# A change to a kernel

A Trainium2 kernel in raw Bass. Each change is traced through the code before it is run; then its result is given, and at the end why.

## The inputs

From the reference program:

~~~python
kernel_name = 'mk_decoder_preln_d1_seqx_r4_4c4cb6'
~~~

The reference program's inputs, by name, type and shape:

~~~text
x: float32 [4, 512, 512]
ctx_2048: float32 [4, 64, 512]
itok_Sx4_0_63: int32 [512, 4]
L0_attn_Wq: float32 [512, 1536]
L0_attn_Wk: float32 [512, 1536]
L0_attn_Wv: float32 [512, 3072]
L0_attn_conv_q: float32 [1536, 4]
L0_attn_conv_k: float32 [1536, 4]
L0_attn_conv_v: float32 [3072, 4]
L0_attn_Wb: float32 [512, 16]
L0_attn_Wa: float32 [512, 16]
L0_attn_A_log: float32 [16]
L0_attn_dt_bias: float32 [16]
L0_attn_Wg: float32 [512, 3072]
L0_attn_norm_weight: float32 [192]
L0_attn_Wo: float32 [3072, 512]
L0_xattn_desc_router: float32 [64, 512]
L0_xattn_W_q: float32 [512, 512]
L0_xattn_b_q: float32 [512]
L0_ffn_gate_w: float32 [2048, 512]
L0_ffn_gate_b: float32 [2048]
L0_ffn_val_w: float32 [2048, 512]
L0_ffn_val_b: float32 [2048]
L0_ffn_out_w: float32 [512, 2048]
L0_ffn_out_b: float32 [512]
~~~

## The kernel

This version passes the check below. Parts that the changes do not touch are left out, as marked.

~~~python
from contextlib import ExitStack
import numpy as np
import concourse.bass as bass
from concourse import mybir
P = 128
F32 = mybir.dt.float32
F16 = mybir.dt.float16
BF16 = mybir.dt.bfloat16
I32 = mybir.dt.int32
U32 = mybir.dt.uint32
ALU = mybir.AluOpType
ACT = mybir.ActivationFunctionType
AXX = mybir.AxisListType.X
ds = bass.ds
B, T, D = 4, 512, 512
H, DK, DV = 16, 96, 192
KC = D // P
NT = B * T // P
CH = T // P
HB = P // 2
LV = 6
QKV = 2 * DK + DV
NS = H * CH
FF = 4 * D
# ... lines 25 to 28 left out
LN_EPS, EPS = 1e-5, 1e-6
# ... lines 30 to 32 left out
N_W, N_C = 3, 16
N_J = N_W * N_C
TERN = N_J // 2 + 1
G_, BETA, EG, NEG = range(4)
# ... lines 37 to 39 left out
C_U, C_GT, C_ID = 0, P, 2 * P
# ... lines 41 to 44 left out
C_ALL = C_MK + 3
C_B = 16
# ... lines 47 to 50 left out
I_STRIDE = C_B * HB + C_B
# ... lines 52 to 67 left out
def over(ap, axis, n):
    a = ap.unsqueeze(axis)
    shape = list(a.shape)
    shape[axis] = n
    return a.broadcast_to(shape)
# ... lines 73 to 76 left out
def stage_norm_and_scalars(nc, io, keep):
    x_sb, hhi, hlo, sc, dec, cst, bank, M, cb = (keep[k] for k in ("x", "hhi", "hlo", "sc", "dec", "cst", "bank", "M", "cb"))
    with ExitStack() as ctx:
        def sb(name, shape, dt=F32):
            return ctx.enter_context(nc.sbuf_tensor("n_" + name, shape, dt))
        def sem(name):
            return ctx.enter_context(nc.semaphore("n_" + name))
# ... lines 84 to 119 left out
        stat = sem("stat")
# ... lines 121 to 296 left out
        self.p, self.pm = u % 2, (u + 1) % 2
# ... lines 298 to 300 left out
        self.project, self.turn, self.recur, self.output = project, turn, recur, output
# ... lines 302 to 310 left out
def stage_delta_rule(nc, io, keep):
    x_sb, hhi, hlo, sc, dec, cst, bank, gam, tern_in, tern_out, smv = (keep[k] for k in ("x", "hhi", "hlo", "sc", "dec", "cst", "bank", "gam", "tern", "tern_out", "smv"))
    with ExitStack() as ctx:
        def sb(name, shape, dt=F32):
            return ctx.enter_context(nc.sbuf_tensor("d_" + name, shape, dt))
        def sem(name):
            return ctx.enter_context(nc.semaphore("d_" + name))
        st = sb("st", [P, KC * DV + 2 * D])
# ... lines 319 to 329 left out
        yv = [sb(f"yv{q}", [P, 2, B, P]) for q in range(2)]
# ... lines 331 to 334 left out
        nsse = sb("nsse", [P, B])
        nrec = sb("nrec", [P, B])
        Dn = sb("Dn", [P, B])
# ... lines 338 to 357 left out
        X = sb("X", [P, B, HB])
        XT = sb("XT", [P, B, P])
        S = sb("S", [DK, B, DV])
        Q = sb("Q", [P, B, DV])
        Dl = sb("Dl", [P, B, DV])
        K2 = sb("K2", [P, B, DK])
        thg = sb("thg", [P, 2 * DV])
        gate = sb("gate", [P, B, DV])
# ... lines 366 to 372 stand in the diff
        ohl = sb("ohl", [P, B, 3, P], F16)
        onT = sb("onT", [P, 3, B, P], F16)
        idh = sb("idh", [P, P], F16)
        fw = sb("fw", [P, D])
        ft = sb("ft", [P, D], BF16)
        fsum = sb("fsum", [P, N_W, N_C])
        fall = sb("fall", [P, N_W])
        rgam = sb("rgam", [P, N_W])
        nround = sb("nround", [P, 1])
        ring = nc.dram_tensor("lt_blocks", (N_BLOCK * R_STRIDE,), F32).ap()
        img = [nc.dram_tensor(f"x_blocks{q}", (N_BLOCK * I_STRIDE,), F32).ap() for q in range(2)]
# ... lines 384 to 395 stand in the diff
        U = cst[:, C_U:C_U + P]
        held = keep["held"]
        def hold(eng, sem, value):
            eng.wait_ge(sem, value)
            if not isinstance(value, int):
                eng.sem_inc(held[str(eng.engine)], 1)
        def past(eng, name, value):
            if not isinstance(value, int):
                if eng.engine == nc.vector.engine:
                    eng.wait_ge(s[name], value)
                else:
                    hold(eng, s[name], value)
            elif value > 0:
                eng.wait_ge(s[name], value)
        @block.sync
        def _(sp):
            def load_a(h):
# ... lines 413 to 415 left out
                for name, at, w, lo, n in (("Wq", Q_AT, DK, 0, DK), ("Wv", V_AT, DV, 0, VM), ("Wk", K_AT, DK, 0, DK),
                                           ("Wv", VE_AT, DV, VM, DV - VM)):
                    src = io["L0_attn_" + name].rearrange("(k p) n -> p k n", p=P)
                    sp.dma_start(st_a[:, :, at:at + n], src[:, :, ds(h * w + lo, n)]).then_inc(s["st_a_in"], 16)
            nwt = io["L0_attn_norm_weight"].rearrange("(p one) -> p one", one=1)
            sp.dma_start(nw[:, 0:1], nwt[0:P]).then_inc(s["par_in"], 16)
            for h in range(2):
                sp.dma_start(nw[h * HB:(h + 1) * HB, 1:2], nwt[P:DV]).then_inc(s["par_in"], 16)
            cq, ck, cv = (io["L0_attn_conv_" + n].rearrange("(h c) k -> c h k", h=H) for n in "qkv")
            v0, v1 = P - DK, 2 * P - DK
            sp.dma_start(cw[0:DK, :, 0, :], cq).then_inc(s["par_in"], 16)
            sp.dma_start(cw[DK:P, :, 0, :], cv[0:v0]).then_inc(s["par_in"], 16)
            sp.dma_start(cw[:, :, 1, :], cv[v0:v1]).then_inc(s["par_in"], 16)
            sp.dma_start(cw[0:DK, :, 2, :], ck).then_inc(s["par_in"], 16)
            sp.dma_start(cw[DK:P, :, 2, :], cv[v1:DV]).then_inc(s["par_in"], 16)
            load_a(0)
            load_a(1)
            def load_go(k):
                hold(sp, s["wa_ready"], min(k + 2, H) if isinstance(k, int) else k + 2)
                sp.dma_start(st_g, io["L0_attn_Wg"].rearrange("(k p) n -> p k n", p=P)[:, :, ds(k * DV, DV)]).then_inc(s["st_g_in"], 16)
# ... lines 436 to 438 left out
            rows = ring.rearrange("(b x) -> b x", b=B)[:, 0:P * P].rearrange("b (p e) -> p b e", p=P)
# ... lines 440 to 462 left out
            def scatter(st):
# ... lines 464 to 471 left out
                for h in range(2):
                    hf, at = slice(h * HB, (h + 1) * HB), h * (HB // C_B) * I_STRIDE
# ... lines 474 to 492 left out
            sp.dma_start(XTb[:, :], io["cst"][0:N_BLOCK, C_IB:C_HOST]).then_inc(s["block_in"], 16)
# ... lines 494 to 496 left out
        def _(pool):
            def prepare():
# ... lines 499 to 502 left out
                nc.gpsimd.tensor_tensor(Y16[:, :, :, :, :].rearrange("p b u w e -> p b (u w e)"), over(ident[:, 0:HB], 1, B),
                                        over(ident[:, HB:P], 1, B), ALU.add).then_inc(s["const_ready"], 1)
                nc.gpsimd.tensor_copy(idh[:, :], ident).then_inc(s["const_ready"], 1)
                hold(pool, s["par_in"], 16 * 8)
                nc.gpsimd.tensor_scalar(cw[:, :, :, :], cw[:, :, :, :], 0.5 / SHW, None, ALU.mult).then_inc(s["const_ready"], 1)
                nc.gpsimd.tensor_scalar(nw[:, :], nw[:, :], SW, None, ALU.mult).then_inc(s["const_ready"], 1)
                nc.gpsimd.memset(nround[:, :], -ROUND).then_inc(s["const_ready"], 1)
            def exponents(n):
                past(pool, "dif_done", n)
# ... lines 512 to 518 stand in the diff
                past(pool, "E_ready", m + 1)
                hold(pool, s["kappa_done"], 4 * m + 2)
                past(pool, "PT_ready", m - 1)
                nc.gpsimd.tensor_tensor(Em[q][:, :, :], E[:, :, :], UB[:, :, :], ALU.mult).then_inc(s["Em_ready"], 1)
                past(pool, "V_ready", m)
                nc.gpsimd.tensor_tensor(kinv[:, :], sse[:, :], phalf[:, :], ALU.pow).then_inc(s["kappa_done"], 1)
            def values(m, q):
                hold(pool, s["kappa_done"], 4 * m + 3)
                past(pool, "tok_read", B * m + B)
                past(pool, "d_done", 2 * m - 2)
                for at, lo, hi in ((V_AT, 0, VM), (VE_AT, VM, DV)):
                    last = nc.gpsimd.tensor_tensor(V[q][:, :, lo:hi], tok[q][:, :, at:at + hi - lo], over(kinv[:, :], 2, hi - lo), ALU.mult)
                last.then_inc(s["V_ready"], 1)
            def step(st):
                n, m, c = st.n, st.n + 1, st.c
                if st.output:
                    past(pool, "ssq_done", B * n)
                    nc.gpsimd.tensor_scalar(ms[:, :], sso[:, :], NORM / DV, None, ALU.mult).then_inc(s["r_ready"], 1)
                    past(pool, "r_ready", 3 * n - 2)
                    nc.gpsimd.tensor_tensor(ms[:, :], ms[:, :], epsq[st.pm][:, :], ALU.add).then_inc(s["r_ready"], 1)
# ... lines 539 to 550 left out
                if st.turn:
# ... lines 552 to 557 left out
                    nc.gpsimd.tensor_scalar(epsq[st.pm][:, :], ss[:, :], EPS, EPS * DK * NORM, ALU.add, ALU.mult).then_inc(s["kappa_done"], 1)
# ... lines 559 to 563 left out
        def _(pe):
# ... lines 565 to 579 left out
                if part == parts - 1:
                    last.then_inc(s["proj_done"], 1)
            def to_tokens(st, i):
# ... lines 583 to 590 stand in the diff
                last.then_inc(s["tok_done"], 1)
            def exponent_sums(st):
                m = st.n + 1
                past(pe, "Gm_ready", m + 1)
                past(pe, "E_ready", m)
                past(pe, "O_ready", 2 * st.n)
                nc.tensor.matmul(bank[5][:, :], cst[:, C_GT:C_GT + P], Gm[:, :, :].rearrange("p b t -> p (b t)"),
# ... lines 598 to 612 stand in the diff
                    last = nc.tensor.matmul(bank[6][:, i * P:(i + 1) * P], key[:, i, :], key[:, i, :], start=True, stop=True)
                last.then_inc(s["key_done"], 1)
# ... lines 615 to 620 stand in the diff
                last.then_inc(s["qk_done"], 1)
            half = (slice(0, HB), slice(HB, P))
            lev = bank[3]
# ... lines 624 to 627 left out
            def y_16(st):
                hold(pe, s["X_loaded"], 64 * st.n + 64)
# ... lines 630 to 680 left out
            def pair_of(st, done, pair, at, lhsT, rhs, rows=P, product=True):
                if not product:
                    pe.sem_inc(s[done], 1)
                    return
                for i in range(2):
                    e = 2 * pair + i
                    last = nc.tensor.matmul(bank[at][0:rows, i * DV:(i + 1) * DV], lhsT(e), rhs(e), start=True, stop=True)
                last.then_inc(s[done], 1)
            def turn_output(st, part):
                n = st.n
                past(pe, "low_ready", n)
                if part == 0 and st.turn:
                    past(pe, "LT_ready", B * n + 2 * B)
                if part == 1 and st.recur:
                    past(pe, "W_ready", B * n + 4)
                for e, g in enumerate(((0, 1), (2,))[part]):
# ... lines 697 to 700 left out
            def output(st, i):
                n = st.n
                if i == 0:
                    past(pe, "onT_ready", 2 * n)
# ... lines 705 to 711 stand in the diff
                         (onT[:, 1, i, :], wh[:, 1, :]), (onT[0:HB, 1, i, :], wl[0:HB, 1, :])]
                for e, (o, w) in enumerate(terms):
                    last = nc.tensor.matmul(bank[(4, 7, 6, 5)[i]][:, :], o, w, start=(e == 0), stop=(e == len(terms) - 1))
                last.then_inc(s["wo_done"], 1)
            def step(st):
                n, c = st.n, st.c
                key, qry = yv[st.p][0:DK, 1, :, :], qT[c]
                def proj(j, part=0, parts=1):
                    if st.project:
                        projection(st, j, part, parts)
# ... lines 722 to 731 stand in the diff
                    proj(1)
                    turn(2)
                    turn(3)
                    proj(2)
# ... lines 736 to 746 left out
                pair_of(st, "ks_done", 1, 5, lambda i: key[:, i, :], lambda i: S[:, i, :], product=c > 0)
                turn(0)
                y_32(st)
                proj(1, 0, 3)
                x_32(st)
                turn(1)
                proj(1, 1, 3)
                proj(1, 2, 3)
                y_join(st)
                past(pe, "W_ready", B * n + 2)
                pair_of(st, "qs_done", 0, 4, lambda i: qry[0:DK, i, :], lambda i: S[:, i, :], product=c > 0)
                turn(2)
                x_join(st)
                past(pe, "PT_ready", n + 1)
                pair_of(st, "qs_done", 1, 7, lambda i: qry[0:DK, i, :], lambda i: S[:, i, :], product=c > 0)
                turn(3)
                if st.output:
                    turn_output(st, 0)
                    turn_output(st, 1)
                proj(2)
# ... lines 767 to 773 left out
                if st.turn:
                    past(pe, "LT_ready", B * n + 2 * B)
                pair_of(st, "d_done", 0, 6, lambda i: XT[:, i, :], lambda i: V[st.p][:, i, :])
                gates(st, 1, (0,))
                past(pe, "x_added", B * n)
                pair_of(st, "d_done", 1, 5, lambda i: XT[:, i, :], lambda i: V[st.p][:, i, :])
                gates(st, 1, (1,))
                past(pe, "D_ready", 2 * n + 1)
                pair_of(st, "pd_done", 0, 6, lambda i: PT[:, i, :], lambda i: Dl[:, i, :])
                past(pe, "D_ready", 2 * n + 2)
                pair_of(st, "pd_done", 1, 5, lambda i: PT[:, i, :], lambda i: Dl[:, i, :])
                if c < CH - 1:
# ... lines 786 to 794 stand in the diff
            def tap0(st, j):
                q, t = 3 * (st.n + 2) + j, ORDER[j]
                past(a, "silu_done", q - 1)
                past(a, "proj_done", q + 1)
                nc.scalar.activation(y[(st.p + j) % 2][:, :, :].rearrange("p b t -> p (b t)"), bank[(st.p + j) % 2][:, :], ACT.Copy,
                                     scale=cw[:, ds(st.kp, 1), t, 3]).then_inc(s["tap0_done"], 1)
            def tanh(st, j):
                q = 3 * (st.n + 2) + j
                past(a, "conv_done", 7 * q + 7)
                past(a, "silu_done", q)
# ... lines 805 to 812 left out
                nc.scalar.activation(wg[0][:, :, :], st_g[:, :, :], ACT.Copy, scale=SW).then_inc(s["wg_high"], 1)
            def high_o(k, q):
                a.wait_ge(s["st_o_in"], k * 48 + 48)
# ... lines 816 to 827 stand in the diff
                    nc.scalar.activation(fw[:, :], fw[:, :], ACT.Abs, accum_out=fsum[:, i // N_C, i % N_C:i % N_C + 1]).then_inc(s["fw_done"], 1)
                    return
                j = i - N_J
                a.wait_ge(s["gam_ready"], 1)
                nc.scalar.activation(fw[:, :], fw[:, :], ACT.Copy, scale=rgam[:, j // N_C:j // N_C + 1], bias=ROUND).then_inc(s["fw_done"], 1)
                a.wait_ge(s["fw_done"], N_J + 2 * j + 1)
                if j:
                    a.wait_ge(tern_out, 16 * j)
                nc.scalar.activation(ft[:, :], fw[:, :], ACT.Sign, bias=nround[:, 0:1]).then_inc(s["fw_done"], 1)
            def tokens(st, i):
                m = st.n + 1
                past(a, "tok_done", B * m + i + 1)
                if i == 0:
                    past(a, "V_ready", m - 1)
                    past(a, "K2_ready", B * st.n)
                nc.scalar.activation(tok[st.pm][:, i, :], bank[2][:, 0:QKV], ACT.Copy).then_inc(s["tok_read"], 1)
            def step(st):
                n = st.n
                def decay():
# ... lines 847 to 849 left out
                    nc.scalar.activation(E[:, :, :].rearrange("p b t -> p (b t)"), bank[5][:, :], ACT.Exp).then_inc(s["E_ready"], 1)
                lev, halves = bank[3], (slice(0, HB), slice(HB, P))
                def copy_x32():
# ... lines 853 to 855 left out
                    for h, hf in enumerate(halves):
                        for u in range(2):
                            at = h * HB + u * 32 + C_B
# ... lines 859 to 861 left out
                def copy_y32():
                    past(a, "yps_done", 3 * n + 2)
                    nc.scalar.activation(Y32[:, :, 0:32], lev[:, 3 * P:4 * P].rearrange("p (b e) -> p b e", b=B), ACT.Copy,
                                         scale=cst[:, C_MK + 2:C_MK + 3]).then_inc(s["Y_ready"], 1)
# ... lines 866 to 884 left out
                def read_qs(pair):
# ... lines 886 to 890 left out
                    for i in (2 * pair, 2 * pair + 1):
                        nc.scalar.activation(Q[:, i, :], bank[(4, 7)[pair]][:, (i % 2) * DV:(i % 2 + 1) * DV], ACT.Copy,
                                             scale=sc[:, EG, ds(n, 1), i]).then_inc(s["qs_read"], 1)
                def gate_tanh(pair):
                    past(a, "gate_done", 2 * n + pair + 1)
                    past(a, "gate_ready", 2 * n + pair)
                    nc.scalar.activation(thg[:, :], bank[(4, 7)[pair]][:, 0:2 * DV], ACT.Tanh, scale=0.5 / SHW).then_inc(s["gtanh_done"], 1)
                def read_d(pair):
                    past(a, "d_done", 2 * n + pair + 1)
                    past(a, "su_done", 2 * n)
                    nc.scalar.activation(Dl[:, 2 * pair:2 * pair + 2, :].rearrange("p b v -> p (b v)"), bank[6 - pair][:, 0:2 * DV],
                                         ACT.Copy).then_inc(s["D_ready"], 1)
# ... lines 903 to 909 stand in the diff
                        nc.scalar.activation(junk[:, i, :], O[:, i, :], ACT.Square, accum_out=sso[:, i:i + 1]).then_inc(s["ssq_done"], 1)
                def high():
                    past(a, "on_ready", B * n)
                    past(a, "onT_done", 2 * n - 2)
                    nc.scalar.activation(ohl[:, :, :, :].rearrange("p b g t -> p b (g t)")[:, :, 0:DV], on[:, :, :],
# ... lines 915 to 921 left out
                def jobs(place):
                    for i in done_jobs(st, place):
                        ternary(i)
                def heads(place):
                    if place == 0 and st.c == 0 and st.recur:
                        high_g(st.k)
                    if place == 0 and st.c == CH - 2 and st.k + 2 < H:
                        high_a(st.k + 2, st.ws)
# ... lines 930 to 936 stand in the diff
                                 (P_, lambda: tap0(st, 2)), (P_, lambda: tanh(st, 1)), (True, lambda: heads(1)), (T_, lambda: jobs(1)), (R_, lambda: gate_tanh(0)),
                                 (R_, lambda: read_d(0)), (R_, lambda: read_d(1)), (T_, turn_block), (P_, lambda: tanh(st, 2)),
                                 (R_, lambda: gate_tanh(1)), (R_, squares)):
                    if go:
                        what()
# ... lines 942 to 945 left out
        def _(v):
# ... lines 947 to 960 left out
            def conv(st, j, tap):
                q, t = 3 * (st.n + 2) + j, ORDER[j]
                if tap == 1:
                    v.wait_ge(s["tap0_done"], q + 1)
                else:
                    v.wait_ge(s["conv_done"], 7 * q + tap - 1)
                yy, pp = y[(st.p + j) % 2], bank[(st.p + j) % 2][:, :].rearrange("p (b t) -> p b t", b=B)
                nc.vector.scalar_tensor_tensor(out=yy[:, :, tap:], in0=pp[:, :, 0:P - tap], scalar=cw[:, ds(st.kp, 1), t, 3 - tap],
                                               in1=yy[:, :, tap:], op0=ALU.mult, op1=ALU.add).then_inc(s["conv_done"], 1)
                if tap < 3:
                    return
                if st.cp:
                    old = tail[st.pm][:, t, :, :]
                    for back in (1, 2, 3):
                        v.wait_ge(s["conv_done"], 7 * q + 2 + back)
                        nc.vector.scalar_tensor_tensor(out=yy[:, :, 0:back], in0=old[:, :, 3 - back:], scalar=cw[:, ds(st.kp, 1), t, 3 - back],
                                                       in1=yy[:, :, 0:back], op0=ALU.mult, op1=ALU.add).then_inc(s["conv_done"], 1)
                nc.vector.tensor_copy(tail[st.p][:, t, :, :], pp[:, :, P - 3:]).then_inc(s["conv_done"], 1 if st.cp else 4)
            def silu(st, j):
                q, t = 3 * (st.n + 2) + j, ORDER[j]
                v.wait_ge(s["tanh_done"], q + 1)
                v.wait_ge(s["conv_done"], 7 * q + 7)
                if t == 0:
                    past(v, "qs_done", 2 * st.n - 2)
                    dst = qT[st.cp][:, :, :]
                else:
# ... lines 987 to 993 stand in the diff
            def step(st):
                n, m, c = st.n, st.n + 1, st.c
                def y16():
                    v.wait_ge(s["yps_done"], 3 * n + 1)
                    for u in range(2):
                        here = slice(u * C_B, (u + 1) * C_B)
                        last = nc.vector.scalar_tensor_tensor(out=Y16[:, :, u, 0, :], in0=bank[3][:, 0:P].rearrange("p (b e) -> p b e", b=B)[:, :, here],
                                                              scalar=cst[:, C_MK + u:C_MK + u + 1],
# ... lines 1002 to 1024 stand in the diff
                def recursion(i):
                    past(v, "rec_done", 13 * m + i)
                    mul, add = ALU.mult, ALU.add
# ... lines 1028 to 1031 left out
                    elif i < 5:
                        corner, a, b = square(XTb, 2, 0, 2), square(XTb, 2, 0, 0)[:, :, 0, 1:2], square(XTb, 2, 2, 2)[:, :, 0, :]
                        M = square(Lb, 2, 0, 2)
# ... lines 1035 to 1057 left out
                def w_pair(pair):
                    v.wait_ge(s["ks_done"], 2 * n + pair + 1)
                    v.wait_ge(s["V_ready"], n + 1)
                    if c == 0:
                        v.sem_inc(s["W_ready"], 2)
                        return
                    for i in (2 * pair, 2 * pair + 1):
                        nc.vector.scalar_tensor_tensor(out=V[st.p][:, i, :], in0=bank[4 + pair][:, (i % 2) * DV:(i % 2 + 1) * DV],
                                                       scalar=sc[:, NEG, ds(n, 1), i], in1=V[st.p][:, i, :],
                                                       op0=ALU.mult, op1=ALU.add).then_inc(s["W_ready"], 1)
                def gate_pair(pair):
                    v.wait_ge(s["gtanh_done"], 2 * n + pair + 1)
                    nc.vector.scalar_tensor_tensor(out=gate[:, 2 * pair:2 * pair + 2, :].rearrange("p b v -> p (b v)"), in0=thg[:, :],
                                                   scalar=1.0, in1=bank[(4, 7)[pair]][:, 0:2 * DV], op0=ALU.add, op1=ALU.mult).then_inc(s["gate_ready"], 1)
                def out_pair(pair):
                    v.wait_ge(s["pd_done"], 2 * n + pair + 1)
                    v.wait_ge(s["qs_read"], B * n + 2 * pair + 2)
                    past(v, "ssq_done", B * n)
                    two = slice(2 * pair, 2 * pair + 2)
                    if c == 0:
                        nc.vector.tensor_copy(O[:, two, :].rearrange("p b v -> p (b v)"), bank[6 - pair][:, 0:2 * DV]).then_inc(s["O_ready"], 1)
                        return
# ... lines 1080 to 1088 stand in the diff
                                                       in1=E[:, i, :], op0=ALU.mult, op1=ALU.mult).then_inc(s["LT_ready"], 1)
                def products():
                    v.wait_ge(s["Em_ready"], n + 1)
                    v.wait_ge(s["qk_done"], n + 1)
                    past(v, "pd_done", 2 * n)
                    nc.vector.tensor_tensor(PT[:, :, :].rearrange("p b t -> p (b t)"), bank[7][:, :],
                                            Em[st.p][:, :, :].rearrange("p b t -> p (b t)"), ALU.mult).then_inc(s["PT_ready"], 1)
                def state():
                    for i in range(B):
                        if i % 2 == 0:
# ... lines 1099 to 1105 stand in the diff
                def norms():
                    v.wait_ge(s["sq_done"], m + 1)
                    past(v, "kappa_done", 4 * m)
                    nc.vector.tensor_reduce(ss[:, :], sq[:, :, :], AXX, ALU.add).then_inc(s["ss_done"], 1)
                def gated():
                    v.wait_ge(s["r_ready"], 3 * n)
                    v.wait_ge(s["O_ready"], 2 * n)
                    v.wait_ge(s["gate_ready"], 2 * n)
# ... lines 1114 to 1117 left out
                def low():
# ... lines 1119 to 1122 left out
                    nc.vector.tensor_tensor(flat[:, :, DV:2 * P], on[:, :, P:DV], flat[:, :, P:DV], ALU.subtract).then_inc(s["low_ready"], 1)
                def add_x(i):
                    v.wait_ge(s["wo_done"], B * (n - 1) + i + 1)
                    xs = x_sb[:, i * CH + (c - 1) % CH, :]
                    nc.vector.scalar_tensor_tensor(out=xs, in0=bank[(4, 7, 6, 5)[i]][:, :], scalar=1.0 / (SO * SW), in1=xs,
                                                   op0=ALU.mult, op1=ALU.add).then_inc(s["x_added"], 1)
                def token_stats():
                    if n == NS - 2:
                        v.wait_ge(s["fw_done"], 3 * N_J)
                    for at in {NS - 2: (0, 1), NS - 1: (2,), NS: (3,)}[n]:
                        for i in range(B):
                            v.wait_ge(s["x_added"], B * (NS - 4 + at) + i + 1)
                            past(v, "aggr", B * at)
                            nc.vector.bn_stats(fw[:, i * 6:i * 6 + 6], x_sb[:, i * CH + at, :]).then_inc(s["stat"], 1)
                        for i in range(B):
                            v.wait_ge(s["stat"], B * at + i + 1)
                            nc.vector.bn_aggr(smv[:, i * CH + at, :], fw[:, i * 6:i * 6 + 6]).then_inc(s["aggr"], 1)
                P_, T_, R_, O_ = st.project, st.turn, st.recur, st.output
                def rec(i):
                    return T_, lambda: recursion(i)
                if n == TERN - 1:
                    v.wait_ge(s["fw_done"], N_J)
                    nc.vector.tensor_reduce(fall[:, :], fsum[:, :, :], AXX, ALU.add).then_inc(s["fsum_ready"], 1)
                def lows(place):
                    if place == 0 and c == 0 and st.recur:
                        low_g(st.k)
                    if place == 1 and c == 0 and st.recur:
# ... lines 1150 to 1164 stand in the diff
            v.wait_ge(s["const_ready"], 8)
            low_a(0, 0)
            v.wait_ge(s["block_in"], 48)
            all_steps(step)
def stage_sets(nc, io, keep):
    x_sb, cst, bank, ffn_mv, M, cb, smv, gam = (keep[k] for k in ("x", "cst", "bank", "ffn_mv", "M", "cb", "smv", "gam"))
    with ExitStack() as ctx:
        def sb(name, shape, dt=F32):
            return ctx.enter_context(nc.sbuf_tensor("s_" + name, shape, dt))
        def sem(name):
            return ctx.enter_context(nc.semaphore("s_" + name))
# ... lines 1176 to 1198 left out
        rows = nc.dram_tensor("gate_rows", (3, FF), BF16).ap()
# ... lines 1200 to 1203 left out
        ident = cst[:, C_ID:C_ID + P]
# ... lines 1205 to 1237 left out
        def _(pe):
            def turn(c):
# ... lines 1240 to 1305 left out
        def _(v):
# ... lines 1307 to 1330 left out
            def finish(c):
                v.wait_ge(s["w0_ready"], c + 1)
                def add(i):
# ... lines 1334 to 1337 left out
                def stat(i):
# ... lines 1339 to 1373 left out
def stage_ffn(nc, io, keep):
    x_sb, cst, bank, mv, gam = (keep[k] for k in ("x", "cst", "bank", "ffn_mv", "gam"))
    wgT, wvT, woT, grow, vb, ob = (keep[k] for k in ("wgT", "wvT", "woT", "grow", "vb", "ob"))
    NH, FB, HF = FF // P, FF // 512, FF // 2
    with ExitStack() as ctx:
        def sb(name, shape, dt=F32):
            return ctx.enter_context(nc.sbuf_tensor("f_" + name, shape, dt))
        def sem(name):
            return ctx.enter_context(nc.semaphore("f_" + name))
# ... lines 1383 to 1408 left out
        def past(eng, sem, value):
            if value > 0:
                eng.wait_ge(sem, value)
# ... lines 1412 to 1419 left out
        def _(pool):
# ... lines 1421 to 1425 left out
            def split(t):
                scale = g4[t % 2][:, 2:3]
                pool.wait_ge(s["hn_ready"], t + 1)
                past(pool, s["hT_done"], t)
                nc.gpsimd.tensor_copy(s6[:, 0:3], scale.broadcast_to([P, 3])).then_inc(s["split_link"], 1)
                pool.wait_ge(s["split_link"], 4 * t + 1)
                nc.gpsimd.tensor_tensor(s2[:, :], scale.broadcast_to([P, 2]), s6[:, 0:2], ALU.subtract).then_inc(s["split_link"], 1)
                pool.wait_ge(s["split_link"], 4 * t + 2)
                nc.gpsimd.tensor_copy(s6[:, 3:5], s2[:, :]).then_inc(s["split_link"], 1)
                pool.wait_ge(s["split_link"], 4 * t + 3)
                nc.gpsimd.tensor_tensor(s6[:, 5:6], s2[:, 0:1], s6[:, 3:4], ALU.subtract).then_inc(s["split_link"], 1)
            def product(t, f):
# ... lines 1438 to 1453 left out
        def _(a):
# ... lines 1455 to 1464 left out
            def silu(t, f):
                fsl = slice(f * 512, (f + 1) * 512)
                if f == 0:
                    a.wait_ge(s["fs_ready"], 2 * t + 2)
                    past(a, s["aq_ready"], 2 * (t - 1))
                a.wait_ge(s["gate_done"], t * FB + f + 1)
                nc.scalar.activation(zg[t % 2][:, fsl], bank[f % 2][:, :], ACT.Silu, scale=fs[t % 3][:, 0:1]).then_inc(s["silu_ready"], 1)
# ... lines 1472 to 1643 left out
def build(nc, io):
    with ExitStack() as ctx:
        keep = {
            "x": ctx.enter_context(nc.sbuf_tensor("x", [P, NT, D], F32)),
            "cst": ctx.enter_context(nc.sbuf_tensor("cst", [P, C_ALL], F32)),
            "M": ctx.enter_context(nc.sbuf_tensor("M", [P, KC, NSET], F32)),
            "cb": ctx.enter_context(nc.sbuf_tensor("cb", [P, CH, NSET], F32)),
            "smv": ctx.enter_context(nc.sbuf_tensor("smv", [P, NT, 2], F32)),
            "gam": ctx.enter_context(nc.sbuf_tensor("gam", [P, N_W], F32)),
            "bank": [ctx.enter_context(nc.psum_tensor(f"bank{i}", [P, 512], F32)) for i in range(8)],
        }
        keep["held"] = {str(e.engine): ctx.enter_context(nc.semaphore(name + "_held"))
                        for name, e in (("pe", nc.tensor), ("act", nc.scalar), ("pool", nc.gpsimd), ("sp", nc.sync))}
        keep["tern_out"] = ctx.enter_context(nc.semaphore("tern_out"))
        keep["ffn_in"] = ctx.enter_context(nc.semaphore("ffn_in"))
        keep["tern"] = [nc.dram_tensor(f"ternary{w}", (P, N_C, D), BF16).ap() for w in range(N_W)]
        with ExitStack() as attn:
            keep["hhi"] = attn.enter_context(nc.sbuf_tensor("hhi", [P, KC, B * T], F16))
            keep["hlo"] = attn.enter_context(nc.sbuf_tensor("hlo", [P, KC, B * T], F16))
            keep["sc"] = attn.enter_context(nc.sbuf_tensor("sc", [P, 4, NS, B], F32))
            keep["dec"] = attn.enter_context(nc.sbuf_tensor("dec", [P, NS, B], F32))
            stage_norm_and_scalars(nc, io, keep)
            stage_delta_rule(nc, io, keep)
        for name, shape, dt in (("wgT", [P, KC, FF], BF16), ("wvT", [P, KC, FF], BF16), ("woT", [P, N_C, D], BF16),
                                ("grow", [6, FF], BF16), ("vb", [P, FF], F32), ("ob", [P, D], F32)):
            keep[name] = ctx.enter_context(nc.sbuf_tensor(name, shape, dt))
        keep["ffn_mv"] = ctx.enter_context(nc.sbuf_tensor("ffn_mv", [P, NT, 2], F32))
# ... lines 1671 to 1675 left out
def kernel(**inputs):
# ... lines 1677 to 1682 left out
    for name in _INS:
        a = _np.ascontiguousarray(inputs[name])
        arrays[f"in_{name}_dram"] = a
        io[name] = nc.dram_tensor(f"in_{name}_dram", a.shape, _mybir.dt.from_np(a.dtype), kind="ExternalInput").ap()
    for name in ("gate_w", "val_w", "out_w"):
        a = _np.ascontiguousarray(_np.asarray(inputs[f"L0_ffn_{name}"]).T)
        arrays[f"turned_{name}"] = a
        io[name + "T"] = nc.dram_tensor(f"turned_{name}", a.shape, _mybir.dt.from_np(a.dtype), kind="ExternalInput").ap()
    a = _np.ascontiguousarray(_np.asarray(inputs["L0_xattn_desc_router"]).T)
    arrays["turned_router"] = a
    io["routerT"] = nc.dram_tensor("turned_router", a.shape, _mybir.dt.from_np(a.dtype), kind="ExternalInput").ap()
    arrays["shape_constants"] = shape_constants()
    io["cst"] = nc.dram_tensor("shape_constants", arrays["shape_constants"].shape, _mybir.dt.float32, kind="ExternalInput").ap()
    io["out"] = nc.dram_tensor("out_0_dram", (B, T, D), _mybir.dt.float32, kind="ExternalOutput").ap()
# ... lines 1697 to 1699 left out
~~~

## The check

Each version is built for the chip and then run in the instruction-level simulator with its race detector on. The run must end, and the outputs must be finite and agree with the reference within bounds. A version can fail by a data race, a semaphore race, a deadlock, NaN or inf, wrong values, a read of memory that it has not written, or a refusal by the build. The simulator fills memory that was never written with NaN and refuses most reads of bytes that still belong to an earlier tile.

## Change 1, to the kernel above

~~~diff
--- before.py
+++ after.py
@@ -366,7 +366,7 @@
         O = sb("O", [P, B, DV])
         on = sb("on", [P, B, DV])
         junk = sb("junk", [P, B, DV])
-        ksq = junk[0:DK, :, :].rearrange("p b v -> p (b v)")[:, 0:B * P].rearrange("p (b t) -> p b t", b=B)
+        diag = junk[:, :, :].rearrange("p b v -> p (b v)")[:, 0:B * P].rearrange("p (b t) -> p b t", b=B)
         sso = sb("sso", [P, B])
         ms = sb("ms", [P, B])
         rn = sb("rn", [P, B])
@@ -384,12 +384,12 @@
         names = """par_in st_a_in st_g_in st_o_in wa_high wg_high
             const_ready wa_ready wg_ready wo_ready
             proj_done tap0_done conv_done tanh_done silu_done tok_done tok_read sq_done ss_done kappa_done V_ready
-            Gm_ready dif_done E_ready Em_ready ksq_done key_done Dn_ready qk_done LT_ready PT_ready
+            Gm_ready dif_done E_ready Em_ready key_done Dn_ready qk_done LT_ready PT_ready
             L_moved rec_done Xb_ready X_stored X_loaded block_in
             ks_done qs_done W_ready qs_read yps_done Y16_ready Y_ready xps_done X_ready x21_done XT_ready
             gate_done gtanh_done gate_ready d_done D_ready pd_done O_ready K2_ready su_done S_ready
             ssq_done r_ready on_ready high_ready low_ready wo_high onT_done onT_ready wo_done x_added
-            fw_in fw_done fsum_ready gam_ready stat aggr""".split()
+            fw_in fw_done fsum_ready fgam_done gam_ready stat aggr""".split()
         s = {name: sem(name) for name in names}
         block = ctx.enter_context(nc.Block())
         ident = cst[:, C_ID:C_ID + P]
@@ -512,7 +512,7 @@
                 nc.gpsimd.tensor_tensor(Gm[:, :, :], over(U, 1, B),
                                         over(sc[:, G_, ds(n, 1), :].squeeze(1), 2, P), ALU.mult).then_inc(s["Gm_ready"], 1)
             def key_decay(m, q):
-                hold(pool, s["Dn_ready"], 3 * m + 3)
+                hold(pool, s["Dn_ready"], 5 * m + 5)
                 past(pool, "Em_ready", m)
                 nc.gpsimd.tensor_tensor(UB[:, :, :], over(cst[:, C_NU:C_NU + P], 1, B), over(Dn[:, :], 2, P), ALU.mult).then_inc(s["kappa_done"], 1)
                 nc.gpsimd.tensor_scalar(sse[:, :], nsse[:, :], -1.0, None, ALU.mult).then_inc(s["kappa_done"], 1)
@@ -583,8 +583,13 @@
                 m = st.n + 1
                 if i == 0:
                     past(pe, "silu_done", 3 * m + 3)
-                    past(pe, "Dn_ready", 3 * m + 1)
                 past(pe, "tok_read", B * m + i)
+                if i == 0 and st.n == TERN - 1:
+                    past(pe, "fsum_ready", 1)
+                    for e, at in enumerate((C_U, C_GT)):
+                        last = nc.tensor.matmul(bank[2][:, 3 * P + 8:3 * P + 8 + N_W], cst[:, at:at + P], fall[:, :], start=(e == 0), stop=(e == 1))
+                    last.then_inc(s["fgam_done"], 1)
+                    past(pe, "fsum_ready", 2)
                 for t in range(3):
                     src = qT[(st.c + 1) % CH][:, i, :] if t == 0 else yv[st.pm][:, t - 1, i, :]
                     last = nc.tensor.transpose(bank[2][:, t * P:(t + 1) * P], src, ident)
@@ -598,15 +603,7 @@
                                  start=True, stop=True).then_inc(s["dif_done"], 1)
             def keys(st):
                 m, key = st.n + 1, yv[st.pm][0:DK, 1, :, :]
-                past(pe, "tok_read", B * m)
-                hold(pe, s["ksq_done"], m + 1)
-                if st.n == TERN - 1:
-                    past(pe, "fsum_ready", 1)
-                    for e, at in enumerate((C_U, C_GT)):
-                        nc.tensor.matmul(bank[2][:, 3 * P + 8:3 * P + 8 + N_W], cst[:, at:at + P], fall[:, :], start=(e == 0), stop=(e == 1))
-                for i in range(B):
-                    last = nc.tensor.matmul(bank[2][:, 3 * P + i:3 * P + i + 1], ksq[:, i, :], cst[0:DK, C_U + P - 1:C_U + P], start=True, stop=True)
-                last.then_inc(s["key_done"], 1)
+                past(pe, "silu_done", 3 * m + 1)
                 past(pe, "LT_ready", B * m)
                 past(pe, "O_ready", 2 * st.n - 1)
                 for i in range(B):
@@ -615,6 +612,7 @@
             def queries(st):
                 n, key = st.n, yv[st.p][0:DK, 1, :, :]
                 past(pe, "S_ready", B * n + B)
+                past(pe, "gate_ready", 2 * n)
                 past(pe, "silu_done", 3 * n + 2)
                 for i in range(B):
                     last = nc.tensor.matmul(bank[7][:, i * P:(i + 1) * P], key[:, i, :], qT[st.c][0:DK, i, :], start=True, stop=True)
@@ -705,7 +703,7 @@
                     past(pe, "wo_ready", st.k + 1 if st.c else st.k)
                 if i < 2 and st.recur:
                     past(pe, "qs_read", B * n + 2 * i + 2)
-                if i < 2 and st.c == 0:
+                if i < 2 and not st.recur:
                     past(pe, "gate_ready", 2 * n - 1 + i)
                 wh, wl = wo[st.wn]
                 terms = [(onT[:, 0, i, :], wh[:, 0, :]), (onT[:, 0, i, :], wl[:, 0, :]), (onT[:, 2, i, :], wh[:, 0, :]),
@@ -722,10 +720,12 @@
                 def turn(i):
                     if st.turn:
                         to_tokens(st, i)
-                proj(0)
+                proj(0, 0, 3)
                 if st.turn:
+                    keys(st)
                     exponent_sums(st)
-                    keys(st)
+                proj(0, 1, 3)
+                proj(0, 2, 3)
                 if not st.recur:
                     turn(0)
                     turn(1)
@@ -786,9 +786,9 @@
                     past(pe, "gate_ready", 2 * n + 1)
                     past(pe, "K2_ready", B * n + B)
                 pair_of(st, "su_done", 0, 4, lambda i: K2[:, i, :], lambda i: Dl[:, i, :], rows=DK, product=c < CH - 1)
-                if c < CH - 1:
-                    past(pe, "gate_ready", 2 * n + 2)
-                pair_of(st, "su_done", 1, 7, lambda i: K2[:, i, :], lambda i: Dl[:, i, :], rows=DK, product=c < CH - 1)
+                if st.turn:
+                    past(pe, "tok_read", B * n + 2 * B)
+                pair_of(st, "su_done", 1, 2, lambda i: K2[:, i, :], lambda i: Dl[:, i, :], rows=DK, product=c < CH - 1)
             all_steps(step)
         @block.scalar
         def _(a):
@@ -816,12 +816,6 @@
                 past(a, "wo_done", B * CH * (k - 1))
                 for i in range(2):
                     nc.scalar.activation(wo[q][0][:, i, :], st_o[:, i, :], ACT.Copy, scale=nw[:, i:i + 1]).then_inc(s["wo_high"], 1)
-            def key_squares(st):
-                m = st.n + 1
-                past(a, "silu_done", 3 * m + 1)
-                past(a, "key_done", 2 * m - 1)
-                past(a, "ssq_done", B * st.n)
-                nc.scalar.activation(ksq[:, :, :], yv[st.pm][0:DK, 1, :, :], ACT.Square).then_inc(s["ksq_done"], 1)
             def ternary(i):
                 a.wait_ge(s["fw_in"], 16 * (i + 1))
                 if i < N_J:
@@ -903,7 +897,7 @@
                 def squares():
                     past(a, "ssq_done", B * n)
                     past(a, "r_ready", 3 * n)
-                    past(a, "key_done", 2 * n + 3 if st.turn else 2 * n + 1)
+                    past(a, "Dn_ready", 5 * n + 7 if st.turn else 0)
                     for i in range(B):
                         if i % 2 == 0:
                             past(a, "O_ready", 2 * n + i // 2 + 1)
@@ -930,7 +924,7 @@
                     if place == 1 and st.c == CH - 1 and st.k + 1 < H:
                         high_o(st.k + 1, 1 - st.wk)
                 P_, T_, R_, O_ = st.project, st.turn, st.recur, st.output
-                for go, what in ((T_, lambda: key_squares(st)), (P_, lambda: tap0(st, 0)), (T_, decay), (True, lambda: heads(0)), (T_, lambda: jobs(0)), (R_, copy_x32), (T_, lambda: tokens(st, 0)),
+                for go, what in ((T_, decay), (P_, lambda: tap0(st, 0)), (True, lambda: heads(0)), (T_, lambda: jobs(0)), (R_, copy_x32), (T_, lambda: tokens(st, 0)),
                                  (R_, copy_y32), (P_, lambda: tanh(st, 0)), (R_, copy_x64), (T_, lambda: tokens(st, 1)), (O_, high), (P_, lambda: tap0(st, 1)),
                                  (R_, copy_yj), (R_, lambda: read_qs(0)), (T_, lambda: tokens(st, 2)), (R_, join), (R_, lambda: read_qs(1)),
                                  (T_, lambda: tokens(st, 3)), (O_, lambda: read_onT(0)), (O_, lambda: read_onT(1)),
@@ -987,7 +981,7 @@
                     past(v, "tok_done", B * (st.n + 1))
                     past(v, "qk_done", st.n + 1 if st.recur else 0)
                     past(v, "ks_done", 2 * st.n + 2 if st.recur else 0)
-                    past(v, "ksq_done", st.n + 1)
+                    past(v, "key_done", st.n + 1)
                     dst = yv[st.p][:, t - 1, :, :]
                 nc.vector.scalar_tensor_tensor(out=dst, in0=th[:, :, :], scalar=1.0, in1=y[(st.p + j) % 2][:, :, :],
                                                op0=ALU.add, op1=ALU.mult).then_inc(s["silu_done"], 1)
@@ -1002,23 +996,25 @@
                                                               in1=cst[:, C_IE:C_IE + P].rearrange("p (b e) -> p b e", b=B)[:, :, here],
                                                               op0=ALU.mult, op1=ALU.add)
                     last.then_inc(s["Y16_ready"], 1)
-                def keyscale(i):
-                    if i == 0:
-                        v.wait_ge(s["key_done"], 2 * m + 1)
-                        past(v, "kappa_done", 4 * m - 2)
-                        nc.vector.tensor_scalar(nsse[:, :], bank[2][:, 3 * P:3 * P + B], EPS, -1.0, ALU.add, ALU.mult).then_inc(s["Dn_ready"], 1)
-                        if n == TERN - 1:
-                            nc.vector.tensor_scalar(gam[:, :], bank[2][:, 3 * P + 8:3 * P + 8 + N_W], 1.0 / (FF * D), 1e-5,
-                                                    ALU.mult, ALU.max).then_inc(s["fsum_ready"], 1)
-                    elif i == 1:
-                        v.wait_ge(s["Dn_ready"], 3 * m + 1)
-                        nc.vector.reciprocal(nrec[:, :], nsse[:, :]).then_inc(s["Dn_ready"], 1)
-                        if n == TERN - 1:
-                            v.wait_ge(s["fsum_ready"], 2)
-                            nc.vector.reciprocal(rgam[:, :], gam[:, :]).then_inc(s["gam_ready"], 1)
-                    else:
-                        v.wait_ge(s["Dn_ready"], 3 * m + 2)
-                        nc.vector.tensor_tensor(Dn[:, :], nrec[:, :], sc[:, BETA, ds(m, 1), :].squeeze(1), ALU.mult).then_inc(s["Dn_ready"], 1)
+                def keyscale():
+                    v.wait_ge(s["key_done"], m + 1)
+                    past(v, "ssq_done", B * n)
+                    nc.vector.tensor_tensor(diag, bank[6][:, :].rearrange("p (b t) -> p b t", b=B), over(ident, 1, B), ALU.mult).then_inc(s["Dn_ready"], 1)
+                    v.wait_ge(s["Dn_ready"], 5 * m + 1)
+                    nc.vector.tensor_reduce(nrec[:, :], diag, AXX, ALU.add).then_inc(s["Dn_ready"], 1)
+                    v.wait_ge(s["Dn_ready"], 5 * m + 2)
+                    past(v, "kappa_done", 4 * m - 2)
+                    nc.vector.tensor_scalar(nsse[:, :], nrec[:, :], EPS, -1.0, ALU.add, ALU.mult).then_inc(s["Dn_ready"], 1)
+                    v.wait_ge(s["Dn_ready"], 5 * m + 3)
+                    nc.vector.reciprocal(nrec[:, :], nsse[:, :]).then_inc(s["Dn_ready"], 1)
+                    v.wait_ge(s["Dn_ready"], 5 * m + 4)
+                    nc.vector.tensor_tensor(Dn[:, :], nrec[:, :], sc[:, BETA, ds(m, 1), :].squeeze(1), ALU.mult).then_inc(s["Dn_ready"], 1)
+                def magnitudes():
+                    v.wait_ge(s["fgam_done"], 1)
+                    nc.vector.tensor_scalar(gam[:, :], bank[2][:, 3 * P + 8:3 * P + 8 + N_W], 1.0 / (FF * D), 1e-5,
+                                            ALU.mult, ALU.max).then_inc(s["fsum_ready"], 1)
+                    v.wait_ge(s["fsum_ready"], 2)
+                    nc.vector.reciprocal(rgam[:, :], gam[:, :]).then_inc(s["gam_ready"], 1)
                 def square(tile, w, row, col):
                     t = tile[:, :]
                     return bass.AP(tensor=t.tensor, offset=t.offset + row * C_B + col, ap=[list(t.ap[0]), [2 * w * (C_B + 1), C_B // (2 * w)], [C_B, w], [1, w]])
@@ -1080,9 +1076,8 @@
                     nc.vector.tensor_tensor(O[:, two, :].rearrange("p b v -> p (b v)"), bank[6 - pair][:, 0:2 * DV],
                                             Q[:, two, :].rearrange("p b v -> p (b v)"), ALU.add).then_inc(s["O_ready"], 1)
                 def masked():
-                    v.wait_ge(s["Dn_ready"], 3 * m + 3)
+                    v.wait_ge(s["Dn_ready"], 5 * m + 5)
                     v.wait_ge(s["E_ready"], m + 1)
-                    v.wait_ge(s["key_done"], 2 * m + 2)
                     past(v, "yps_done", 3 * m - 3)
                     for i in range(B):
                         nc.vector.scalar_tensor_tensor(out=LT[st.pm][:, i, :], in0=bank[6][:, i * P:(i + 1) * P], scalar=Dn[:, i:i + 1],
@@ -1099,7 +1094,7 @@
                             v.wait_ge(s["su_done"], 2 * n + i // 2 + 1)
                         if c < CH - 1:
                             nc.vector.scalar_tensor_tensor(out=S[:, i, :], in0=S[:, i, :], scalar=dec[0:DK, ds(n, 1), i],
-                                                           in1=bank[(4, 7)[i // 2]][0:DK, (i % 2) * DV:(i % 2 + 1) * DV],
+                                                           in1=bank[(4, 2)[i // 2]][0:DK, (i % 2) * DV:(i % 2 + 1) * DV],
                                                            op0=ALU.mult, op1=ALU.add).then_inc(s["S_ready"], 1)
                         elif i % 2 == 1:
                             nc.vector.memset(S[:, i - 1:i + 1, :], 0.0).then_inc(s["S_ready"], 2)
@@ -1150,15 +1145,14 @@
                         low_o(st.k, st.wk)
                     if place == 1 and c == CH - 2 and st.k + 2 < H:
                         low_a(st.k + 2, st.ws)
-                for go, what in ((P_, lambda: conv(st, 0, 1)), (T_, lambda: keyscale(0)), (T_, lambda: keyscale(1)), (T_, lambda: keyscale(2)),
-                                 (T_, masked), (R_, y16), (P_, lambda: conv(st, 0, 2)), (R_, products), (P_, lambda: conv(st, 0, 3)),
-                                 (R_, lambda: w_pair(0)), (R_, lambda: w_pair(1)), (True, lambda: lows(0)), (P_, lambda: silu(st, 0)), (O_, gated), rec(0), rec(1),
+                for go, what in ((T_, keyscale), (T_, masked), (R_, y16), (P_, lambda: conv(st, 0, 1)), (P_, lambda: conv(st, 0, 2)), (R_, products), (P_, lambda: conv(st, 0, 3)),
+                                 (R_, lambda: w_pair(0)), (R_, lambda: w_pair(1)), (n == TERN - 1, magnitudes), (True, lambda: lows(0)), (P_, lambda: silu(st, 0)), (O_, gated), rec(0), rec(1),
                                  rec(2), rec(3), (O_, low), (P_, lambda: conv(st, 1, 1)), (P_, lambda: conv(st, 1, 2)), rec(4),
                                  (P_, lambda: conv(st, 1, 3)), rec(5), (T_, norms), rec(6), (True, lambda: lows(1)), (P_, lambda: silu(st, 1)), rec(7),
                                  (O_, lambda: add_x(0)), rec(8), (O_, lambda: add_x(1)), rec(9), (P_, lambda: conv(st, 2, 1)), rec(10),
                                  (O_, lambda: add_x(2)), rec(11), (O_, lambda: add_x(3)), (n >= NS - 2, token_stats), rec(12), (P_, lambda: conv(st, 2, 2)),
                                  (R_, lambda: gate_pair(0)), (P_, lambda: conv(st, 2, 3)), (P_, lambda: silu(st, 2)),
-                                 (R_, lambda: gate_pair(1)), (R_, lambda: out_pair(0)), (R_, lambda: out_pair(1)), (R_, state)):
+                                 (R_, lambda: out_pair(0)), (R_, lambda: out_pair(1)), (R_, state), (R_, lambda: gate_pair(1))):
                     if go:
                         what()
             nc.vector.memset(S[:, :, :], 0.0).then_inc(s["S_ready"], B)
~~~

### Trace

1. The diff, hunk by hunk.
 - `ksq` becomes `diag`, a [P, B, P] view of `junk`.
 - The semaphore `ksq_done` goes and `fgam_done` is added.
 - `key_decay` waits on `Dn_ready` 5m+5.
 - `to_tokens` loses a `Dn_ready` wait and gains the `fall` matmuls into bank 2 columns 392..394.
 - `keys` loses the `ksq` matmuls, so `key_done` rises once per turn.
 - `queries` gains `gate_ready` 2n; `output` waits on `gate_ready` when not recurring.
 - `proj(0)` is split in three, with `keys` and `exponent_sums` after the first part.
 - `su_done` pair 1 moves from bank 7 to bank 2 and waits on `tok_read`.
 - ScalarE loses `key_squares`; `squares` waits on `Dn_ready`; its job order changes.
 - `silu` waits on `key_done`; `keyscale` is rewritten; `magnitudes` is new; `masked` drops a wait; `state` reads bank 2.
 - VectorE's order changes; `gate_pair(1)` comes last.

2. Counts of `Dn_ready`. `keyscale` increments five times per turn: diag product, reduce, nsse, reciprocal, Dn. With m = 0 the values are 1..5, and waits at 5m+1..5m+4 sit between them. `masked` and `key_decay` wait for 5m+5: 5, 10, and for the last turn m = 63, 320. `squares` at step n with a turn waits 5n+7 = 5m+2, which is the reduce, the last reader of `diag`. Without a turn (n = 63) the wait is 0; the last `diag` reader was at m = 63 in step 62, and `squares` of step 63 waits on `O_ready`, issued later on VectorE behind waits that include `masked`-derived results. These counts agree.

3. `diag` against `junk`. Writer `keyscale` at m waits `ssq_done` B*n, all squares of steps up to n-1. `squares` of step n writes after the reduce. Ordered both ways. The diag at m over the reduce at m-1 is ordered by the `Dn_ready` waits of the later links. `nrec` is written by the reduce, read by nsse, rewritten by the reciprocal and read by Dn. The reduce at m+1 over Dn's read at m: does anything wait for it? `masked` waits 5m+5 on the same engine. Closed.

4. `nsse` and `Dn` against the pool. nsse waits `kappa_done` 4m-2, that is 4(m-1)+2: both the UB and sse operations of m-1, which read Dn and nsse. Closed for both.

5. `key_done` per turn is one: m+1. `keyscale` waits m+1, which covers bank 6. `masked` runs behind `keyscale` on VectorE, whose wait on `key_done` already passed. `silu` waits `key_done` st.n+1: for the buffer st.p in step n, previously read by keys of step n-1 (m = n), whose increment is n+1. Correct. The ordinary wait stands inside `past` in the printed code.

6. Bank 6 before `keys`. It waits `LT_ready` B*m and `O_ready` 2n-1. Among the users of bank 6 in step n-1: `d_done` pair 0, read by `read_d(0)`; `pd_done` pair 0, read by `out_pair(0)`, which is `O_ready` 2(n-1)+1 = 2n-1. `output(2)` also uses bank 6, read by `add_x(2)`; where in step n-1 does it stand? Before `d_done` in the printed order seems likely; those lines are left out and unchanged. `exponent_sums` still waits `O_ready` 2n for bank 5. Does diag reading bank 6 collide with another engine? PE's next writer of bank 6 in step n is `turn_output(st, 0)` or, at n = 0, `d_done`, either of which waits `LT_ready` B*n+2B, after `masked`. For `output(2)`, `onT_ready` 2n stems from `on`, hence from `gated`, which VectorE issues after `masked`; completion there rests on its chain of waits, and `y_16` on PE depends on X of an earlier step. Unchanged by this diff in kind.

7. `keys` reads `yv[st.pm]` and now waits `silu_done` 3m+1. Does it cover the key? Silu order follows `ORDER`, left out; the removed `key_squares` used the same 3m+1 for the key, with `yv[st.pm][0:DK,1]`. Closed by that line.

8. Bank 2. su pair 1 writes bank 2 in step n; it waits `tok_read` B*n+2B = B*(m+1), all token copies of this step. Without a turn at n = 63, c = CH-1, product is False. Reader `state` reads bank 2 for i = 2, 3. Next writer: `to_tokens` i = 0 in step n+1 waits `tok_read` B*m and `silu_done` 3m+3 with m = n+2 relative shift: for step n+1, m = n+2 and 3n+9. Is `state` of step n ordered before the transposes of step n+1? At step n silu uses q = 3(n+2)+j, so j = 2 gives 3n+9 after completion. In VectorE's list `silu(st,2)` stands before `state`, so that wait does not cover it. When the step recurs, `turn(0)` comes after `pair_of(ks_done, 1, 5, … S[:, i, :])` whose predecessors presumably wait on S; `queries` waits `S_ready` B*n+B, with n the current step: initial memset B plus B per step, so B*(n+1)+B in step n+1 covers all state of step n. Where is `queries` called? In the omitted lines 736 to 746 before `turn(0)`, or elsewhere; no other printed place can hold it before products need `qk_done`, which VectorE issues before `w_pair`; and the ks pair reading S needs it too. The first step after a negative n has no state yet. This closes as far as printed lines show.

9. `fall` matmuls at n = 23 (N_J = 48, TERN = 25, so n = 24). They write columns 392..394 of bank 2 before the transposes, after `tok_read` B*m and, by PE order, after the S waits. VectorE reduces `fall`, `fsum_ready` 1, at the start of step 24, before `keyscale`; then `magnitudes` after `w_pair(1)`. PE waits for `fsum_ready` 2 before transposing. Does `w_pair(1)` need PE work past `turn(0)`? It needs `ks_done` 2n+2, and that pair is issued before `turn(0)`. It also needs `V_ready` n+1, pool work for the previous turn, not this one's tokens. `conv(0,3)` needs `proj_done` through tap0, and proj(0) parts precede. `products` needs `qk_done`, before. No cycle. `magnitudes` increments `fsum_ready` once, so 2; gam's read waits 2. The transposes write columns 0..383, and ScalarE's token copy reads 0:QKV = 384.

10. Bank 7 and bank 4 after moving `gate_pair(1)`. `gates(st,1,...)` writes bank 7 and `gate_pair(1)` reads it last in step n, `gate_ready` 2n+2. Next writer of bank 7 in step n+1: `queries` waits 2(n+1). Closed. `output(1)` on bank 7 with recursion comes after `qs_read`; without it waits `gate_ready` 2n-1+i, = 2n for i = 1. `thg`: `gate_tanh(1)` waits `gate_ready` 2n+1.

11. Deadlock check of the new order. ScalarE runs `read_d` before `gate_tanh(1)`, then `squares`, which needs `O_ready` from `out_pair`, now issued ahead of `gate_pair(1)`. `out_pair` waits `pd_done` and `qs_read`; su pair 1 no longer waits `gate_ready` 2n+2, and pair 0's 2n+1 comes from `gate_pair(0)`, earlier. No cycle. In `(P_, silu 2)`, `tanh(2)` precedes `gate_tanh(1)`. `decay` first on ScalarE needs `dif_done`, after `keys` on PE; `keys` needs `O_ready` 2n-1, `silu_done` 3m+1, `LT_ready`, all of the prior step. PE's `proj(0,0,3)` comes before, writing bank st.p: its guards are in omitted lines. `tap0` waits `proj_done` q+1, raised only at part 2. `masked` before `conv(0,1)` waits `E_ready`, from `decay`, first on ScalarE. `masked` also waits `yps_done` 3m-3 = 3n, the previous step.

12. Pool: `key_decay` needs `E_ready` and `Dn_ready`; `exponents` needs `dif_done` n. The `norms` wait `kappa_done` 4m is unchanged.

13. Legality. `diag`: one PSUM input, one SBUF broadcast `over(ident,1,B)`, fp32 output in SBUF; the same broadcast form is used on the pool. Key squared norms are the diagonal of the K Kᵀ Gram: products off the diagonal are multiplied by 0, and bank 6 is wholly written with finite values, so no NaN arises. ident starts at partition 0 with `diag`. Each entry of the diagonal equals the sum of squares over DK partitions.

14. Weighing. The riskiest new access is su pair 1 in bank 2, closed on the write side by `past(pe, "tok_read", B * n + 2 * B)` and on the read side by the `S_ready` wait of `queries` before the next transposes. Residual risk lies in the omitted `queries` call and the projection guards. No printed line leads to a failure; the forecast is a pass.

Verdict before the run: it passes the check (chance of passing: 77 in 100).

### Result

The version passed the check. It also gave the right result on a Trainium2 chip.

## Why change 1 passed

A near version failed with a data race:

~~~text
PsumBankConflict: PSUM bank conflict (core 0): PE WRITE(bank7) and the earlier DVE READ(bank7) both use PSUM bank 7, partitions 0-31, and nothing orders them: the earlier instruction is DVE instruction #221 and engine PE is only synchronized with DVE instructions through #220.
[cut]
~~~

From that version to this one:

~~~diff
--- before.py
+++ after.py
@@ -613,4 +613,5 @@
                 n, key = st.n, yv[st.p][0:DK, 1, :, :]
                 past(pe, "S_ready", B * n + B)
+                past(pe, "gate_ready", 2 * n)
                 past(pe, "silu_done", 3 * n + 2)
                 for i in range(B):
@@ -703,5 +704,5 @@
                 if i < 2 and st.recur:
                     past(pe, "qs_read", B * n + 2 * i + 2)
-                if i < 2 and st.c == 0:
+                if i < 2 and not st.recur:
                     past(pe, "gate_ready", 2 * n - 1 + i)
                 wh, wl = wo[st.wn]
@@ -758,5 +759,4 @@
                 x_join(st)
                 past(pe, "PT_ready", n + 1)
-                past(pe, "gate_ready", 2 * n)
                 pair_of(st, "qs_done", 1, 7, lambda i: qry[0:DK, i, :], lambda i: S[:, i, :], product=c > 0)
                 turn(3)
~~~

The easiest break was bank 7. The change moves `gate_pair(1)`, which reads `bank[(4, 7)[pair]]`, behind `state` on VectorE, and drops `past(pe, "gate_ready", 2 * n + 2)` when `su_done` pair 1 moves to bank 2. In the earlier kernel that wait held PE until the read was done, on steps with `c < CH - 1`.

PE's next bank 7 writer is then `queries` of the following step. Its `S_ready` wait, `B * n + B`, covers only `state`, now issued before `gate_pair(1)`. The new line `past(pe, "gate_ready", 2 * n)` covers it: `gate_ready` rises by two per recurring step, so 2n means both gate reads through step n-1 are complete.

The near version had that wait only before `qs_done` pair 1, after `queries` had written. Its message names a PE write of bank 7 against DVE #221, with PE synchronized through #220. Likely #220 is the last `state` instruction and #221 is `gate_pair(1)`; the message does not name them.

The rule comes from the message and the Trainium skill's PSUM page: two engines must not use one bank and quadrant at once. The `output` hunk is not the cure: with recursion, `queries` stands earlier on PE, and at n = 64 `c` is 0, so the old condition waited too.

The trace in hindsight. The forecast was right. Step 10 decided it: "`queries` waits 2(n+1). Closed." is the line the near version lacked. Step 14 instead called bank 2 the riskiest access; the near run shows bank 7 was a real break.

Step 9 is false in "at n = 23": `TERN` = 48 // 2 + 1 = 25, so `n == TERN - 1` is 24, as its own parenthesis says.

Step 8 placed `queries` before `turn(0)` by inference, with its call left out; step 6 rested on unprinted `output` placement, step 11 on unprinted projection guards. The passing run raised no fault at those places, and the chip run gave the right result; neither proves the inferred call position.

To carry over. When a PSUM read is moved later on its engine, find the bank's next writer on the other engine and check that a wait before that first write covers the moved read, not just an instruction issued ahead of it.
